# A change to a kernel

A Trainium2 kernel in raw Bass. Each change is traced through the code before it is run; then its result is given, and at the end why.

## The inputs

From the reference program:

~~~python
kernel_name = 'mk_adaln_ffn_d2_seqx_r4_22ac69'
~~~

The reference program's inputs, by name, type and shape:

~~~text
x: float32 [8, 256, 512]
cond_2048: float32 [8, 512]
L0_cond_W_emb: float32 [512, 1024]
L0_cond_b_emb: float32 [1024]
L0_cond_g_norm: float32 [512]
L0_cond_W_qkv: float32 [512, 1536]
L0_cond_g_q: float32 [32]
L0_cond_g_k: float32 [32]
L0_cond_W_out: float32 [512, 512]
L0_ffn_w_up_q: int32 [2048, 512]
L0_ffn_w_up_scale: float32 [2048, 8]
L0_ffn_b_up: float32 [2048]
L0_ffn_w_up_lora_a: float32 [512, 16]
L0_ffn_w_up_lora_b: float32 [16, 2048]
L0_ffn_w_down_q: int32 [512, 2048]
L0_ffn_w_down_scale: float32 [512, 32]
L0_ffn_b_down: float32 [512]
L0_ffn_w_down_lora_a: float32 [2048, 16]
L0_ffn_w_down_lora_b: float32 [16, 512]
L1_cond_coupling: float32 [512, 512]
L1_cond_bias: float32 [512]
L1_ffn_Wr: float32 [512, 8]
L1_ffn_Wg: float32 [8, 512, 352]
L1_ffn_Wu: float32 [8, 512, 352]
L1_ffn_Wd: float32 [8, 352, 512]
L1_ffn_Sg: float32 [512, 1408]
L1_ffn_Su: float32 [512, 1408]
L1_ffn_Sd: float32 [1408, 512]
L1_ffn_Wsg: float32 [512, 1]
~~~

## The kernel

This version passes the check below. Parts that the changes do not touch are left out, as marked.

~~~python
import concourse.bass as bass
from concourse import mybir
from contextlib import ExitStack
F32, F16, BF16, I32 = mybir.dt.float32, mybir.dt.float16, mybir.dt.bfloat16, mybir.dt.int32
ALU = mybir.AluOpType
ACT = mybir.ActivationFunctionType
AX = mybir.AxisListType
P = 128
B, T, N = 8, 256, 512
NC = N // P
HEADS, DH = 16, 32
HPC = P // DH
H0 = 2048
HC = H0 // P
QBLOCK = 64
R = 16
PIECE = 1024
PIECES = 2 * NC * H0 // PIECE
DT, EPSILON, ALPHA, BETA, CLAMP = 0.01, 0.08, 0.7, 0.8, 20.0
def layer0(nc, dram, xs):
    ctx = ExitStack()
    with ctx:
        sb = lambda n, s, d=F32: ctx.enter_context(nc.sbuf_tensor(n, s, d))
        sem = lambda n: ctx.enter_context(nc.semaphore(n))
        w_emb = sb("w_emb", [P, NC, 2 * N])
        early = w_emb[:].rearrange("p c n -> p (c n)")
        qk = early[:, 0:2 * NC * T].rearrange("p (c a t) -> p c a t", a=2, t=T)
        pr = early[:, 2048:3072].rearrange("p (u a t) -> p u a t", u=2, a=2)
        prT = early[:, 3072:4096].rearrange("p (u a t) -> p u a t", u=2, a=2)
# ... lines 30 to 54 left out
        rs = sb("rs", [P, 2, T])
        nmax = sb("nmax", [P, 2, 2])
        psum_e = sb("psum_e", [P, HEADS, 2])
        rinv = sb("rinv", [P, HEADS, 2])
        late = sb("late", [P, 3 * NC * T])
        o = late[:, 0:1024].rearrange("p (a n) -> p a n", a=2)
        oT = late[:, 1024:2048].rearrange("p (c t) -> p c t", c=NC)
        x1 = late[:, 2048:3072].rearrange("p (c t) -> p c t", c=NC)
        lora_up, lora_dn = late[0:R, 0:N + H0], late[32:32 + R, 0:N + H0]
        bank = [ctx.enter_context(nc.psum_tensor(f"l0bank{i}", [P, 512], F32)) for i in range(8)]
        G, Rb, Ob, D = bank[0:2], bank[2:4], bank[4:6], bank[6:8]
        names = ("x_in xs_in emb_in qkv_in codes0 codes1 lora vec_in eye mm_ss mm_lora a_sqx a_rstd a_sq a_hr a_v a_exp a_up "
                 "p_nrm p_qk p_hr p_v p_s p_t p_pv p_ot p_wo p_up p_dn d_xn d_qk d_max d_pt d_o d_ot d_x1 d_x2 chain achain amps gch wo_in stage scaled").split()
        S = {n: sem("l0_" + n) for n in names}
        block = ctx.enter_context(nc.Block())
        xv = xs[:, 0:NC * B * T].rearrange("p (c b t) -> p c b t", c=NC, b=B)
        codes_in = [S["codes0"], S["codes1"]]
        RELUS = HC // 2
        def ffn_schedule():
            heads, n = [], 4
            for h in range(HEADS):
                k = 2 if h < 12 else 1
                heads.append(list(range(n, n + k)))
                n += k
            assert n == 2 * HC
            return [0, 1], [2, 3], heads
        ffn_first, ffn_second, ffn_heads = ffn_schedule()
        @block.sync
        def _(sp):
            sp.dma_start(vecs[:, 0:62], dram["vecs"]).then_inc(S["vec_in"], 16)
            sp.dma_start(b_dn[:], dram["b_dn"]).then_inc(S["vec_in"], 16)
            sp.dma_start(b_scan[:], dram["b_scan"]).then_inc(S["vec_in"], 16)
            sp.dma_start(w_emb[:], dram["w_emb"]).then_inc(S["emb_in"], 16)
            for half, factors in enumerate((lora_up, lora_dn)):
                sp.dma_start(factors, dram["lora"][half]).then_inc(S["lora"], 16)
            for h in range(PIECES):
                u = h % 2
                if h >= 2:
                    sp.wait_ge(S["stage"], h - 1)
                if h < PIECES // 2:
                    cols = slice(h % 2 * PIECE, h % 2 * PIECE + PIECE)
                    sp.dma_start(codes[u], dram["up_q"][:, h // 2, cols]).then_inc(codes_in[u], 16)
                    for half in range(2):
                        sp.dma_start(scales[u][half * 64:half * 64 + 64, :],
                                     dram["up_s"][2 * (h // 2) + half, cols].partition_broadcast(64)).then_inc(codes_in[u], 16)
                else:
                    hc = 2 * (h - PIECES // 2)
                    sp.dma_start(codes[u], dram["dn_q"][:, hc:hc + 2, :].rearrange("p a n -> p (a n)")).then_inc(codes_in[u], 16)
                    for a in range(2):
                        for half in range(2):
                            sp.dma_start(scales[u][half * 64:half * 64 + 64, a * N:(a + 1) * N],
                                         dram["dn_s"][2 * (hc + a) + half].partition_broadcast(64)).then_inc(codes_in[u], 16)
                if h == 3:
                    sp.dma_start(w_out[:], dram["w_out"]).then_inc(S["wo_in"], 16)
        @block.gpsimd
        def _(pl):
            pl.memset(ones[:], 1.0).then_inc(S["gch"], 1)
            pl.memset(ident[:], 0.0).then_inc(S["gch"], 1)
            pl.memset(headones[:], 1.0).then_inc(S["gch"], 1)
            pl.memset(eps, 1e-6).then_inc(S["gch"], 1)
            pl.wait_ge(S["gch"], 4)
            pl.affine_select(out=ident[:], in_=ident[:], compare_op=ALU.not_equal, fill=1.0, base=0,
                             pattern=[[-1, P]], channel_multiplier=1).then_inc(S["gch"], 1)
            hv = headones[:].rearrange("p (h d) -> p h d", d=DH)
            pl.affine_select(out=hv, in_=hv, compare_op=ALU.is_ge, fill=0.0, base=0,
                             pattern=[[-DH, HPC], [0, DH]], channel_multiplier=1).then_inc(S["gch"], 1)
            pl.wait_ge(S["gch"], 6)
            pl.affine_select(out=hv, in_=hv, compare_op=ALU.is_ge, fill=0.0, base=DH - 1,
                             pattern=[[DH, HPC], [0, DH]], channel_multiplier=-1).then_inc(S["eye"], 1)
        @block.scalar
        def _(act):
            act.dma_start(xv[:, :, 0, :], dram["x"][:, :, 0, :]).then_inc(S["x_in"], 16)
            act.dma_start(w_qkv[:], dram["w_qkv"]).then_inc(S["qkv_in"], 16)
            act.dma_start(xv[:, :, 1:, :], dram["x"][:, :, 1:, :]).then_inc(S["xs_in"], 16)
            act.wait_ge(S["eye"], 1)
            act.wait_ge(S["vec_in"], 48)
            act.wait_ge(S["x_in"], 16)
            nc.scalar.preload_act_table_set("natural_log_exp_and_others")
            def relu(n, j):
                act.wait_ge(S["p_up"], n * RELUS + j + 1)
                for i in range(2):
                    ins = act.activation(hid[:, 2 * j + i, :], D[j % 2][:, i * T:(i + 1) * T], ACT.Relu, bias=b_up[:, 2 * j + i:2 * j + i + 1])
                ins.then_inc(S["a_up"], 1)
            def batch(b, ffn):
                act.activation(sq[:], xv[:, :, bass.ds(b, 1), :].rearrange("p c o t -> p c (o t)"), ACT.Square).then_inc(S["a_sqx"], 1)
                act.wait_ge(S["p_nrm"], b + 1)
                act.activation(rs[:, 0, :], Rb[0][:, 0:T], ACT.Ln, scale=1.0 / N, bias=eps).then_inc(S["achain"], 1)
                act.wait_ge(S["achain"], b * 5 + 1)
                act.activation(rs[:, 1, :], rs[:, 0, :], ACT.Exp, scale=-0.5).then_inc(S["a_rstd"], 1)
                def square(c):
                    act.wait_ge(S["p_qk"], b * NC + c + 1)
                    act.activation(sqh[:, c % 2], G[c % 2][:].rearrange("p (a t) -> p a t", a=2), ACT.Square).then_inc(S["a_sq"], 1)
                square(0)
                for c in range(NC):
                    if c + 1 < NC:
                        square(c + 1)
                    act.wait_ge(S["p_hr"], b * NC + c + 1)
                    act.activation(rh[:, c % 2], Rb[c % 2][:].rearrange("p (a t) -> p a t", a=2), ACT.Ln, scale=1.0 / DH, bias=eps).then_inc(S["achain"], 1)
                    act.wait_ge(S["achain"], b * 5 + 2 + c)
                    act.activation(rh[:, c % 2], rh[:, c % 2], ACT.Exp, scale=-0.5).then_inc(S["a_hr"], 1)
                for i in range(2):
                    act.wait_ge(S["p_v"], b * 2 + i + 1)
                    act.activation(v[:, i, :], Ob[i][:], ACT.Copy).then_inc(S["a_v"], 1)
                if ffn:
                    relu(b - 1, 0)
                    relu(b - 1, 1)
                for h in range(HEADS):
                    if ffn and h:
                        for part in ffn_heads[h - 1]:
                            if part < HC and part % 2:
                                relu(b - 1, part // 2)
                    act.wait_ge(S["d_max"], b * HEADS + h + 1)
                    for qc in range(2):
                        ins = act.activation(pr[:, h % 2, qc, :], G[h % 2][:, qc * T:(qc + 1) * T], ACT.Exp,
                                             bias=nmax[:, h % 2, qc:qc + 1], accum_out=psum_e[:, h, qc:qc + 1])
                    ins.then_inc(S["a_exp"], 1)
            batch(0, False)
            act.wait_ge(S["xs_in"], 16)
            with act.Fori(1, B) as b:
                batch(b, True)
            for j in range(RELUS):
                relu(B - 1, j)
# ... lines 177 to 317 left out
        def _(dve):
            count = [0]
            def link(ins, at=None):
                count[0] += 1
                ins.then_inc(S["chain"], 1)
                dve.wait_ge(S["chain"], count[0] if at is None else at + count[0])
# ... lines 324 to 329 left out
            dve.scalar_tensor_tensor(g_q, g_q, DH ** -0.5, g_k, ALU.mult, ALU.mult).then_inc(S["amps"], 1)
            base = count[0]
            KD = 2
# ... lines 333 to 336 left out
                dve.scalar_tensor_tensor(scales[u], codes[u], 7.5, scales[u], ALU.subtract, ALU.mult).then_inc(S["scaled"], 1)
# ... lines 338 to 346 left out
            def second(n, i):
                dve.wait_ge(S["p_dn"], n * 2 + i + 1)
                for c in (2 * i, 2 * i + 1):
                    slot = xv[:, c, bass.ds(n, 1), :].rearrange("p o t -> p (o t)")
                    ins = dve.scalar_tensor_tensor(slot, D[i][:, (c % 2) * T:(c % 2 + 1) * T], bias2[:, c:c + 1], slot, ALU.add, ALU.add)
                ins.then_inc(S["d_x2"], 1)
            def batch(b, ffn):
                count[0] = 0
                at = base + b * KD
                xb = xv[:, :, bass.ds(b, 1), :].rearrange("p c o t -> p c (o t)")
                dve.wait_ge(S["a_rstd"], b + 1)
                link(dve.tensor_tensor(xn[:], xb, rs[:, 1:2, :].to_broadcast([P, NC, T]), ALU.mult), at)
                for c in range(NC):
                    ins = dve.tensor_scalar(xn[:, c, :], xn[:, c, :], amp[:, c, bass.ds(b, 1)], ss[:, NC + c, bass.ds(b, 1)], ALU.mult, ALU.add)
                ins.then_inc(S["d_xn"], 1)
                for c in range(NC):
                    dve.wait_ge(S["a_hr"], b * NC + c + 1)
                    dve.scalar_tensor_tensor(qk[:, c, 0, :], G[c % 2][:, 0:T], g_q, rh[:, c % 2, 0, :], ALU.mult, ALU.mult)
                    dve.tensor_tensor(qk[:, c, 1, :], G[c % 2][:, T:2 * T], rh[:, c % 2, 1, :], ALU.mult).then_inc(S["d_qk"], 1)
                def row_max(h):
                    dve.wait_ge(S["p_s"], b * HEADS + h + 1)
                    dve.tensor_reduce(nmax[:, h % 2, :], G[h % 2][:].rearrange("p (a t) -> p a t", a=2), AX.X, ALU.max, negate=True).then_inc(S["d_max"], 1)
                row_max(0)
                for h in range(HEADS):
                    if h + 1 < HEADS:
                        if h >= 1:
                            dve.wait_ge(S["a_exp"], b * HEADS + h)
                        row_max(h + 1)
                    dve.wait_ge(S["p_t"], b * HEADS + h + 1)
                    dve.tensor_copy(prT[:, h % 2].rearrange("p a t -> p (a t)"), Rb[h % 2][:]).then_inc(S["d_pt"], 1)
                    if not ffn:
                        restore(h)
                    elif h == HEADS - 2:
                        second(b - 1, 0)
                dve.wait_ge(S["a_exp"], (b + 1) * HEADS)
                link(dve.reciprocal(rinv[:], psum_e[:]), at)
                dve.wait_ge(S["p_pv"], b + 1)
                for qc in range(2):
                    ins = dve.tensor_tensor(o[:, qc, :].rearrange("p (h d) -> p h d", d=DH), Ob[qc][:].rearrange("p (h d) -> p h d", d=DH),
                                            rinv[:, :, qc:qc + 1].to_broadcast([P, HEADS, DH]), ALU.mult)
                ins.then_inc(S["d_o"], 1)
                if ffn:
                    second(b - 1, 1)
                for i in range(2):
                    dve.wait_ge(S["p_ot"], b * 2 + i + 1)
                    dve.tensor_copy(oT[:, 2 * i:2 * i + 2, :].rearrange("p a t -> p (a t)"), D[i][:]).then_inc(S["d_ot"], 1)
                for i in range(2):
                    dve.wait_ge(S["p_wo"], b * 2 + i + 1)
                    if i == 0:
                        dve.wait_ge(S["d_ot"], b * 2 + 2)
                    dve.tensor_tensor(x1[:, 2 * i:2 * i + 2, :].rearrange("p a t -> p (a t)"), G[i][:], oT[:, 2 * i:2 * i + 2, :].rearrange("p a t -> p (a t)"), ALU.add).then_inc(S["d_x1"], 1)
                assert count[0] == KD
            batch(0, False)
            with dve.Fori(1, B) as b:
                batch(b, True)
            for i in range(2):
                second(B - 1, i)
E1, F1, FS = 8, 352, 1408
LANES = P // E1
TE = F1 // LANES
TS = FS // P
TILES = TE + TS
G = 32
NG = T // G
GT = G * B
W = NC * B
RK = [DT / 2, DT / 2, DT, DT / 6]
SHIFT = 2.0 ** 13
def linear_terms():
    import numpy as np
    q, p, d, q2, q3, q4 = np.eye(6)
    e = EPSILON * BETA
    p2 = p + DT / 2 * e * (q - p)
    p3 = p + DT / 2 * e * (q2 - p2)
    p4 = p + DT * e * (q3 - p3)
    rows = [q + RK[0] * (d - p / BETA), q + RK[1] * (d - p2 / BETA), q + RK[2] * (d - p3 / BETA),
            (-q + q2 + 2 * q3 + q4) / 3 + RK[3] * (d - p4 / BETA),
            (-p + p2 + 2 * p3 + p4) / 3 + RK[3] * e * (q4 - p4)]
    return np.array(rows)
def layer1(nc, dram, xs, out):
    ctx = ExitStack()
    with ctx:
        sb = lambda n, s, d=F32: ctx.enter_context(nc.sbuf_tensor(n, s, d))
        sem = lambda n: ctx.enter_context(nc.semaphore(n))
        cT = sb("cT", [P, NC, N])
        chi = sb("chi", [P, NC, N], F16)
        clo = sb("clo", [P, NC, N], F16)
        kp = sb("kp", [P, 8])
        b_scan = sb("b_scan1", [P, NC])
# ... lines 436 to 442 left out
        cq, cp, cd = (sb(n, [P, 5, W]) for n in ("coef_q", "coef_p", "coef_d"))
        c2 = sb("coef2", [P, 3, W]); c3 = sb("coef3", [P, 2, W]); c4 = sb("coef4", [P, 2, W])
        A = [sb(f"lin{u}", [P, 5, W]) for u in range(2)]
        md, mp_ = (sb(n, [P, 5, W]) for n in ("from_drive", "from_p"))
        mq = sb("from_q", [P, 4, W])
        ms, ms3, ms4 = (sb(n, [P, r, W]) for n, r in (("from_q2", 3), ("from_q3", 2), ("from_q4", 2)))
        zeros = sb("zeros", [P, 512], BF16)
        trace = sb("trace", [P, NC, G, B])
        qg = sb("qg", [P, NC, GT])
        wgu = sb("wgu", [P, 2, 2, NC, P])
        wd = sb("wd", [P, 2, N])
        wr = sb("wr", [P, NC, E1 + 1])
        ident = sb("ident1", [P, P])
        lanes = sb("lanes", [P, E1])
        rt = sb("rt", [P, 2, E1 + 1]); top = sb("top", [P, 2, 8]); topi = sb("topi", [P, 2, 8], mybir.dt.uint32); topf = sb("topf", [P, 2, 8])
        ex = sb("ex", [P, 2, E1 + 1]); es = sb("es", [P, 2, 4]); msk = sb("msk", [P, 2, 2, E1]); wide = sb("wide", [P, 2, 2, P])
        neg = sb("neg", [P, 2])
        gates = sb("gates", [P, 2, GT])
        sg = sb("sg", [P, GT]); ha = sb("ha", [P, GT]); hb = sb("hb", [P, GT]); hg = sb("hg", [P, 2, GT])
        oo = sb("oo", [P, NC, G, B])
        pscan = ctx.enter_context(nc.psum_tensor("pscan", [P, NC, 2, B], F32))
        pg = ctx.enter_context(nc.psum_tensor("pg", [P, 512], F32))
        pu = ctx.enter_context(nc.psum_tensor("pu", [P, 512], F32))
        pd = [ctx.enter_context(nc.psum_tensor(f"pd{i}", [P, 512], F32)) for i in range(2)]
        pr_ = ctx.enter_context(nc.psum_tensor("prouter", [P, 512], F32))
        names = ("cin vin eye par mx kps scale_rdy linit coef th_ready t32_ready sq_ready tl_ready ic_ready q_ready clip_ready pclip_ready e_ready "
                 "traced lin_ready copied dchain pchain wg0 wg1 wd0 wd1 up_done dn_done gate_done sg_ready ha_ready hb_ready hid_ready fin out_ready stored "
                 "spseq plseq dveseq rt_mm rt_max rt_exp rt_wide rt_tr gates_ready rchain rachain").split()
        S = {n: sem("l1_" + n) for n in names}
        wsem = [S["wg0"], S["wg1"]]; dsem = [S["wd0"], S["wd1"]]
        block = ctx.enter_context(nc.Block())
        v3 = lambda ap: ap.rearrange("p (c b) -> p c b", b=B)
        xv = xs[:, 0:NC * B * T].rearrange("p (c b t) -> p c b t", c=NC, b=B)
        def drive(t):
            return xs[:, bass.ds(t, NC * B * T)].rearrange("p (c b t) -> p c b t", c=NC, b=B)[:, :, :, 0]
        coefs = linear_terms()
        def walk(eng, before, step, after):
            with eng.Fori(0, G // 2) as i:
                for u in range(2):
                    step(None, i, u, 2 * i + u, True, False)
            with eng.Fori(0, NG - 1) as seg:
                before(seg)
                for u in range(2):
                    step(seg, 0, u, G + seg * G + u, True, True)
                with eng.Fori(1, G // 2) as i:
                    for u in range(2):
                        step(seg, i, u, G + seg * G + 2 * i + u, True, True)
                after(seg)
            before(NG - 1)
            for u in range(2):
                step(NG - 1, 0, u, None, False, True)
            with eng.Fori(1, G // 2) as i:
                for u in range(2):
                    step(NG - 1, i, u, None, False, True)
            after(NG - 1)
        def is_first(i, u):
            return isinstance(i, int) and i == 0 and u == 0
        def gate_row(i, u):
            return (i * 3) // 32 if u else (i * 3 - 3) // 32
        @block.sync
        def _(sp):
            sp.dma_start(cT[:], dram["coupling"]).then_inc(S["cin"], 16)
            sp.dma_start(b_scan[:], dram["b_scan"]).then_inc(S["vin"], 16)
            sp.dma_start(wr[:], dram["w_router"]).then_inc(S["vin"], 16)
            sp.dma_start(state[0][:], dram["cond"]).then_inc(S["vin"], 16)
            sp.dma_start(qraw[:], dram["cond"]).then_inc(S["vin"], 16)
            def load(tile, slot, done):
                sp.wait_ge(S["up_done"], done)
                sp.sem_inc(S["spseq"], 1)
                sp.dma_start(wgu[:, slot].rearrange("p a c f -> p (a c f)"),
                             dram["w_tiles"][bass.ds(tile, 1), :, 0:2 * N].rearrange("o p n -> (o p) n")).then_inc(wsem[slot], 16)
                sp.wait_ge(S["dn_done"], done)
                sp.sem_inc(S["spseq"], 1)
                sp.dma_start(wd[:, slot, :],
                             dram["w_tiles"][bass.ds(tile, 1), :, 2 * N:3 * N].rearrange("o p n -> (o p) n")).then_inc(dsem[slot], 16)
            with sp.Fori(0, NG) as seg:
                done = seg * TILES + 2
                load(0, 0, done)
                load(1, 1, done - 1)
                with sp.Fori(1, G // 2) as i:
                    for u in range(2):
                        load(2 * i + u, u, done + 2 * i + u - 1)
                load(TILES - 1, 0, done + TILES - 2)
                sp.wait_ge(S["out_ready"], seg * NC + NC + 1)
                sp.sem_inc(S["spseq"], 1)
                sp.dma_start(out[:, :, bass.ds(seg * G, G), :], oo[:]).then_inc(S["stored"], 16)
            sp.wait_ge(S["stored"], 16 * (NG + 1))
        @block.gpsimd
        def _(pl):
# ... lines 532 to 551 left out
            K = 7
            def next_linear(t, u, k, at, pclips):
                dv = drive(t).unsqueeze(1).to_broadcast([P, 5, NC, B])
                pl.tensor_tensor(md[:].rearrange("p r (c b) -> p r c b", b=B), dv, cd[:].rearrange("p r (c b) -> p r c b", b=B), ALU.mult).then_inc(S["pchain"], 1)
                pl.wait_ge(S["pclip_ready"], pclips)
                pl.tensor_tensor(mp_[:], rows(pst[:], 5), cp[:], ALU.mult).then_inc(S["pchain"], 1)
                pl.wait_ge(S["pchain"], at + k + 2)
                pl.tensor_tensor(A[u][:], md[:], mp_[:], ALU.add).then_inc(S["lin_ready"], 1)
                pl.wait_ge(S["lin_ready"], t + 1)
                pl.sem_inc(S["plseq"], 1)
            next_linear(0, 0, 0, 0, 1)
            def step(seg, i, u, t, scan, tile):
# ... lines 564 to 567 left out
                pl.tensor_tensor(mq[:], rows(state[0][:], 4), cq[:, 1:5, :], ALU.mult).then_inc(S["pchain"], 1)
# ... lines 569 to 571 left out
                pl.tensor_tensor(ms[:], rows(state[1][:], 3), c2[:], ALU.mult).then_inc(S["pchain"], 1)
                pl.wait_ge(S["e_ready"], t * 3 + 1)
                pl.sem_inc(S["plseq"], 1)
                pl.wait_ge(S["pchain"], at + 2)
                pl.tensor_tensor(A[u][:, 2:5, :], A[u][:, 2:5, :], ms[:], ALU.add).then_inc(S["e_ready"], 1)
                pl.wait_ge(S["q_ready"], t * 4 + 3)
                pl.tensor_tensor(ms3[:], rows(state[2][:], 2), c3[:], ALU.mult).then_inc(S["pchain"], 1)
                pl.wait_ge(S["e_ready"], t * 3 + 2)
                pl.sem_inc(S["plseq"], 1)
                pl.wait_ge(S["pchain"], at + 3)
                pl.tensor_tensor(A[u][:, 3:5, :], A[u][:, 3:5, :], ms3[:], ALU.add).then_inc(S["pchain"], 1)
                pl.wait_ge(S["q_ready"], t * 4 + 4)
                pl.sem_inc(S["plseq"], 1)
                pl.wait_ge(S["pchain"], at + 4)
                pl.tensor_tensor(ms4[:], rows(state[3][:], 2), c4[:], ALU.mult).then_inc(S["pchain"], 1)
                pl.wait_ge(S["pchain"], at + 5)
                pl.tensor_tensor(A[u][:, 3:5, :], A[u][:, 3:5, :], ms4[:], ALU.add).then_inc(S["e_ready"], 1)
                pl.wait_ge(S["e_ready"], t * 3 + 3)
                pl.sem_inc(S["plseq"], 1)
# ... lines 591 to 593 left out
        def _(act):
            act.wait_ge(S["scale_rdy"], 1)
            nc.scalar.preload_act_table_set("exp_and_others")
            def step(seg, i, u, t, scan, tile):
                for s in range(4):
                    if scan:
                        src = qraw if s == 0 else state[s]
                        act.wait_ge(S["q_ready"], t * 4 + s + 1)
                        act.activation(th[:, :, 0, :], v3(src[:]), ACT.Tanh).then_inc(S["th_ready"], 1)
                        act.activation(t32[:], src[:], ACT.Tanh).then_inc(S["t32_ready"], 1)
                        if s == 0:
                            act.wait_ge(S["clip_ready"], t + 1)
                        act.activation(sq[:], state[s][:], ACT.Square).then_inc(S["sq_ready"], 1)
                    if tile and s == 2:
                        silu(seg * TILES + 2 * i + u)
            def silu(n):
                act.wait_ge(S["gate_done"], n + 1)
                act.activation(sg[:], pg[:, 0:GT], ACT.Tanh, scale=0.5).then_inc(S["sg_ready"], 1)
            def before(seg):
                act.wait_ge(S["traced"], seg * G + G)
                act.wait_ge(S["up_done"], seg * TILES + 2)
                act.activation(qg[:], trace[:].rearrange("p c t b -> p c (t b)"), ACT.Copy).then_inc(S["copied"], 1)
                act.wait_ge(S["rt_max"], seg + 1)
                for c in range(2):
                    act.activation(ex[:, c, 0:E1], rt[:, c, 0:E1], ACT.Exp, bias=neg[:, c:c + 1], accum_out=es[:, c, 0:1])
                    ins = act.activation(ex[:, c, E1:E1 + 1], rt[:, c, E1:E1 + 1], ACT.Exp, scale=-1.0)
                ins.then_inc(S["rt_exp"], 1)
            walk(act, before, step, lambda seg: silu(seg * TILES + TILES - 1))
        @block.tensor
        def _(pe):
            mm = nc.tensor.matmul
            pe.wait_ge(S["eye"], 2)
            pe.wait_ge(S["vin"], 64)
            pe.wait_ge(S["scale_rdy"], 1)
            pe.wait_ge(S["coef"], 1)
            pe.sem_inc(S["up_done"], 2)
            pe.sem_inc(S["dn_done"], 2)
            def gate(slot, n, ks):
                if 0 in ks:
                    pe.wait_ge(wsem[slot], 16 * loads(slot, n))
                    pe.wait_ge(S["ha_ready"], n[0] * TILES + n[1] + 1)
                for k in ks:
                    ins = mm(pg[:, 0:GT], wgu[:, slot, 0, k, :], qg[:, k, :], start=(k == 0), stop=(k == NC - 1))
                if NC - 1 in ks:
                    ins.then_inc(S["gate_done"], 1)
            def up(slot, n, ks):
                if 0 in ks:
                    pe.wait_ge(S["hb_ready"], n[0] * TILES + n[1] + 1)
                for k in ks:
                    ins = mm(pu[:, 0:GT], wgu[:, slot, 1, k, :], qg[:, k, :], start=(k == 0), stop=(k == NC - 1))
                if NC - 1 in ks:
                    ins.then_inc(S["up_done"], 1)
            def down(slot, seg, j, dloads, ms_):
                if 0 in ms_:
                    pe.wait_ge(S["hid_ready"], seg * TILES + j + 1)
                    pe.wait_ge(dsem[slot], dloads)
                for m in ms_:
                    ins = mm(pd[m // 2][:, (m % 2) * GT:(m % 2 + 1) * GT], wd[:, slot, m * P:(m + 1) * P], hg[:, slot, :],
                             start=False, stop=False, skip_group_check=True)
                if NC - 1 in ms_:
                    ins.then_inc(S["dn_done"], 1)
            def loads(slot, n):
                seg, i = n[0], n[2]
                return seg * (17 if slot == 0 else 16) + i + 1
            def down_loads(u, seg, i):
                return 16 * (seg * 17 + i + 1) if u else 16 * (seg * 16 + i)
            def step(seg, i, u, t, scan, tile):
                if tile:
                    n = (seg, 2 * i + u, i)
# ... lines 663 to 682 left out
            def before(seg):
                pe.wait_ge(S["copied"], seg + 1)
                for c in range(2):
                    for k in range(NC):
                        ins = mm(pr_[:, 16 * c:16 * c + E1 + 1], qg[:, k, c * P:(c + 1) * P], wr[:, k, :], start=(k == 0), stop=(k == NC - 1))
                ins.then_inc(S["rt_mm"], 1)
                pe.wait_ge(S["out_ready"], seg * NC + 1)
                for i in range(2):
                    mm(pd[i][:], zeros[:, 0:P], zeros[:], start=True, stop=False, skip_group_check=True)
                pe.wait_ge(S["rt_wide"], seg + 1)
                for r in range(2):
                    for c in range(2):
                        ins = nc.tensor.transpose(pr_[:, r * GT + c * P:r * GT + (c + 1) * P], wide[:, c, r, :], ident[:])
                ins.then_inc(S["rt_tr"], 1)
# ... lines 697 to 704 left out
        def _(dve):
            setup = [0]
            def link(ins):
                setup[0] += 1
                ins.then_inc(S["rchain"], 1)
                dve.wait_ge(S["rchain"], setup[0])
            dve.wait_ge(S["cin"], 16)
            dve.tensor_reduce(kp[:, 0:1], cT[:].rearrange("p c n -> p (c n)"), AX.X, ALU.max, apply_absolute_value=True).then_inc(S["mx"], 1)
            dve.wait_ge(S["par"], 1)
            link(dve.tensor_scalar(kp[:, 1:2], kp[:, 1:2], 2.0 ** -100, None, ALU.max))
            ki = kp[:].bitcast(I32)
            link(dve.tensor_scalar(ki[:, 2:3], ki[:, 1:2], 0x7F800000, None, ALU.bitwise_and))
            link(dve.reciprocal(kp[:, 3:4], kp[:, 2:3]))
            link(dve.tensor_scalar(kp[:, 3:4], kp[:, 3:4], SHIFT, None, ALU.mult))
            for s in range(4):
                link(dve.tensor_scalar(kp[:, 4 + s:5 + s], kp[:, 2:3], RK[s] / SHIFT, None, ALU.mult))
            link(dve.tensor_scalar(chi[:], cT[:], kp[:, 3:4], None, ALU.mult))
            link(dve.scalar_tensor_tensor(clo[:], cT[:], kp[:, 3:4], chi[:], ALU.mult, ALU.subtract))
            dve.wait_ge(S["vin"], 64)
            link(dve.tensor_scalar(unshift[:], b_scan[:], -1.0, ALPHA / BETA, ALU.mult, ALU.add))
            dve.tensor_scalar(pst[:], state[0][:], BETA, ALPHA, ALU.mult, ALU.subtract).then_inc(S["pclip_ready"], 1)
            dve.sem_inc(S["scale_rdy"], 1)
            dve.sem_inc(S["q_ready"], 1)
            dve.sem_inc(S["clip_ready"], 1)
            dve.sem_inc(S["ha_ready"], 1)
            dve.sem_inc(S["hb_ready"], 1)
            dve.sem_inc(S["out_ready"], 1)
            dve.sem_inc(S["stored"], 16)
            K = 13
            def step(seg, i, u, t, scan, tile):
                k = [0]
                def chain(ins):
                    k[0] += 1
                    ins.then_inc(S["dchain"], 1)
                    dve.wait_ge(S["dchain"], t * K + k[0])
                for s in range(4):
                    bulk = tile and not is_first(i, u)
                    if bulk and not scan and s < 2:
                        (hidden_up, hidden_gate)[s](seg, 2 * i + u - 1, 1 - u, gate_row(i, u))
                    if scan:
                        nxt = state[s + 1] if s < 3 else qraw
                        dve.wait_ge(S["t32_ready"], t * 4 + s + 1)
                        dve.tensor_tensor(th[:, :, 1, :], v3(t32[:]), th[:, :, 0, :], ALU.subtract).then_inc(S["tl_ready"], 1)
                        dve.wait_ge(S["sq_ready"], t * 4 + s + 1)
                        chain(dve.scalar_tensor_tensor(cub[:], sq[:], -3.0, state[s][:], ALU.add, ALU.mult))
                        if s == 0:
                            chain(dve.scalar_tensor_tensor(base[:], cub[:], -RK[s] / 3, state[0][:], ALU.mult, ALU.add))
                            dve.wait_ge(S["lin_ready"], t + 1)
                            chain(dve.tensor_tensor(base[:], base[:], A[u][:, 0, :], ALU.add))
                            if bulk:
# ... lines 755 to 760 left out
                        if s == 3:
                            dve.tensor_scalar(pst[:], A[u][:, 4, :], BETA * CLAMP - ALPHA, -BETA * CLAMP - ALPHA, ALU.min, ALU.max).then_inc(S["pclip_ready"], 1)
                        dve.wait_ge(S["ic_ready"], t * 4 + s + 1)
                        chain(dve.scalar_tensor_tensor(v3(part[:]), pscan[:, :, 1, :], kp[:, 4 + s:5 + s], v3(base[:]), ALU.mult, ALU.add))
                        dve.scalar_tensor_tensor(v3(nxt[:]), pscan[:, :, 0, :], kp[:, 4 + s:5 + s], v3(part[:]), ALU.mult, ALU.add).then_inc(S["q_ready"], 1)
                        if s == 3:
                            dve.wait_ge(S["q_ready"], t * 4 + 5)
                            dve.tensor_scalar(state[0][:], qraw[:], CLAMP, -CLAMP, ALU.min, ALU.max).then_inc(S["clip_ready"], 1)
                            dve.tensor_scalar(trace[:, :, bass.ds(2 * i + u, 1), :].rearrange("p c o b -> p c (o b)"), v3(qraw[:]), CLAMP, -CLAMP, ALU.min, ALU.max).then_inc(S["traced"], 1)
                    if tile and s == 2:
                        act_gate(seg * TILES + 2 * i + u)
            def act_gate(n):
                dve.wait_ge(S["sg_ready"], n + 1)
                dve.scalar_tensor_tensor(ha[:], sg[:], 1.0, pg[:, 0:GT], ALU.add, ALU.mult).then_inc(S["ha_ready"], 1)
            def hidden_up(seg, j, slot, row):
                n = seg * TILES + j
                dve.wait_ge(S["up_done"], n + 3)
                dve.wait_ge(S["ha_ready"], n + 2)
                dve.tensor_tensor(hb[:], ha[:], pu[:, 0:GT], ALU.mult).then_inc(S["hb_ready"], 1)
            def hidden_gate(seg, j, slot, row):
                n = seg * TILES + j
                dve.wait_ge(S["hb_ready"], n + 2)
                dve.wait_ge(S["dn_done"], n + 2 if isinstance(j, int) and j == 0 else n + 1)
                g = gates[:, bass.ds(row, 1), :].rearrange("p o t -> p (o t)") if not isinstance(row, int) else gates[:, row, :]
                dve.tensor_tensor(hg[:, slot, :], hb[:], g, ALU.mult).then_inc(S["hid_ready"], 1)
            RL = 10
            def before(seg):
                k = [0]
                base_ = setup[0]
                def chain(ins, wait=True):
                    k[0] += 1
                    ins.then_inc(S["rchain"], 1)
                    if wait:
                        dve.wait_ge(S["rchain"], base_ + seg * RL + k[0])
                dve.wait_ge(S["copied"], seg + 1)
                dve.wait_ge(S["rt_mm"], seg + 1)
                chain(dve.tensor_copy(rt[:], pr_[:, 0:32].rearrange("p (c e) -> p c e", c=2)[:, :, 0:E1 + 1]))
                dve.sem_inc(S["dveseq"], 1)
                for c in range(2):
                    ins = dve.max(top[:, c, :], rt[:, c, 0:E1])
                chain(ins)
                dve.sem_inc(S["dveseq"], 1)
                for c in range(2):
                    dve.max_index(topi[:, c, :], top[:, c, :], rt[:, c, 0:E1])
                dve.tensor_scalar(neg[:], top[:, :, 0:1].rearrange("p c o -> p (c o)"), -1.0, None, ALU.mult).then_inc(S["rt_max"], 1)
                dve.wait_ge(S["rt_max"], seg + 1)
                chain(dve.tensor_copy(topf[:], topi[:]))
                for c in range(2):
                    ins = dve.tensor_scalar(msk[:, c, 0, :], lanes[:], topf[:, c, 0:1], None, ALU.is_equal)
                chain(ins)
                for c in range(2):
                    ins = dve.scalar_tensor_tensor(msk[:, c, 1, :], lanes[:], topf[:, c, 1:2], msk[:, c, 0, :], ALU.is_equal, ALU.add)
                chain(ins)
                dve.wait_ge(S["rt_exp"], seg + 1)
                chain(dve.tensor_scalar(es[:, :, 1:2], es[:, :, 0:1], 2.0, None, ALU.mult), False)
                chain(dve.tensor_scalar(es[:, :, 2:3], ex[:, :, E1:E1 + 1], 1.0, 2.0, ALU.add, ALU.mult))
                chain(dve.reciprocal(es[:, :, 1:3], es[:, :, 1:3]))
                for c in range(2):
                    ins = dve.scalar_tensor_tensor(msk[:, c, 0, :], msk[:, c, 1, :], es[:, c, 1:2], ex[:, c, 0:E1], ALU.mult, ALU.mult)
                chain(ins)
                for c in range(2):
                    dve.tensor_copy(wide[:, c, 0, :].rearrange("p (e r) -> p e r", r=LANES), msk[:, c, 0, :].unsqueeze(2).to_broadcast([P, E1, LANES]))
                    ins = dve.tensor_copy(wide[:, c, 1, :], es[:, c, 2:3].to_broadcast([P, P]))
                ins.then_inc(S["rt_wide"], 1)
                dve.wait_ge(S["rt_tr"], seg + 1)
                chain(dve.tensor_copy(gates[:].rearrange("p a t -> p (a t)"), pr_[:]))
                dve.sem_inc(S["dveseq"], 1)
                assert k[0] == RL, k
            def after(seg):
                hidden_up(seg, TILES - 2, 1, 1)
                hidden_gate(seg, TILES - 2, 1, 1)
                act_gate(seg * TILES + TILES - 1)
                hidden_up(seg, TILES - 1, 0, 1)
                hidden_gate(seg, TILES - 1, 0, 1)
                dve.wait_ge(S["dn_done"], seg * TILES + TILES + 2)
                dve.wait_ge(S["stored"], 16 * seg + 16)
                for c in range(NC):
                    dve.scalar_tensor_tensor(oo[:, c], pd[c // 2][:, (c % 2) * GT:(c % 2 + 1) * GT].rearrange("p (t b) -> p t b", b=B), unshift[:, c:c + 1],
                                             xv[:, c, :, bass.ds(seg * G, G)].rearrange("p b t -> p t b"), ALU.add, ALU.add).then_inc(S["out_ready"], 1)
            walk(dve, before, step, after)
def build(nc, dram, out):
    with nc.sbuf_tensor("xs", [P, NC * B * T + T], F32) as xs:
        layer0(nc, dram, xs)
        layer1(nc, dram, xs, out)
def arranged(inputs, np):
    g = lambda n: np.asarray(inputs[n])
    rows = lambda a: a.reshape(a.shape[0] // P, P, *a.shape[1:])
    part = lambda a: np.moveaxis(rows(a), 0, 1)
    up_q, dn_q = g("L0_ffn_w_up_q").T, g("L0_ffn_w_down_q").T
    a = {
        "x": np.ascontiguousarray(part(g("x").transpose(2, 0, 1))),
        "w_emb": part(g("L0_cond_W_emb")), "w_qkv": part(g("L0_cond_W_qkv")), "w_out": part(g("L0_cond_W_out")),
        "up_q": part(up_q), "dn_q": part(dn_q), "up_s": g("L0_ffn_w_up_scale").T, "dn_s": g("L0_ffn_w_down_scale").T,
        "lora": np.stack([np.concatenate([g("L0_ffn_w_up_lora_a").T, g("L0_ffn_w_up_lora_b")], 1),
                          np.concatenate([g("L0_ffn_w_down_lora_a").T, g("L0_ffn_w_down_lora_b")], 1)]),
        "vecs": np.concatenate([part(g("cond_2048").T).reshape(P, NC * B), part(g("L0_cond_b_emb")), part(g("L0_cond_g_norm")),
                                part(g("L0_ffn_b_up")), np.tile(g("L0_cond_g_q"), HPC)[:, None], np.tile(g("L0_cond_g_k"), HPC)[:, None]], 1),
        "b_dn": part(g("L0_ffn_b_down")), "b_scan": part(g("L1_cond_bias")),
    }
    def columns(e, s):
        mixed = g(e).reshape(E1, N, TE, LANES).transpose(2, 1, 0, 3).reshape(TE, NC, P, P)
        shared = g(s).reshape(NC, P, TS, P).transpose(2, 0, 1, 3)
        return np.concatenate([mixed, shared], 0).transpose(0, 2, 1, 3).reshape(TILES, P, N)
    down = np.concatenate([g("L1_ffn_Wd").reshape(E1, TE, LANES, N).transpose(1, 0, 2, 3).reshape(TE, P, N), g("L1_ffn_Sd").reshape(TS, P, N)], 0)
    a["w_tiles"] = np.concatenate([columns("L1_ffn_Wg", "L1_ffn_Sg"), columns("L1_ffn_Wu", "L1_ffn_Su"), down], 2)
    a["coupling"] = part(g("L1_cond_coupling").T)
    a["cond"] = part(g("cond_2048").T).reshape(P, W)
    a["w_router"] = part(np.concatenate([g("L1_ffn_Wr"), g("L1_ffn_Wsg")], 1))
    return {k: np.ascontiguousarray(v) for k, v in a.items()}
def kernel(**inputs):
# ... lines 871 to 875 left out
    arrays, dram = {}, {}
    for name, a in arranged(inputs, _np).items():
        arrays[f"in_{name}"] = a
        dram[name] = nc.dram_tensor(f"in_{name}", a.shape, _mybir.dt.from_np(a.dtype), kind="ExternalInput").ap()
    out = nc.dram_tensor("out", (P, NC, T, B), _mybir.dt.float32, kind="ExternalOutput").ap()
# ... lines 881 to 884 left out
~~~

## The check

Each version is built for the chip and then run in the instruction-level simulator with its race detector on. The run must end, and the outputs must be finite and agree with the reference within bounds. A version can fail by a data race, a semaphore race, a deadlock, NaN or inf, wrong values, a read of memory that it has not written, or a refusal by the build. The simulator fills memory that was never written with NaN and refuses most reads of bytes that still belong to an earlier tile. The race detector takes semaphore waits and drains, with what follows from them, as order. Queue order serves between TensorE's matmuls and transposes, except in the row-tile case below; on another engine it does not order a compute instruction's write after an earlier compute instruction's read, whatever the distance. It also counts as data races, when nothing orders them, two engines on one PSUM bank and 32-partition quadrant, reads included; two matmuls from different row tiles of one tiling mode into one bank and quadrant; and two Pool instructions in which different Q7 cores both read or both write the same 16 partitions, the cores being counted from each operand's start partition. A wait on an engine's compute instruction covers its earlier compute instructions. Most reads of SBUF or PSUM bytes last written under another tensor's name are refused, padding included.

## Change 1, to the kernel above

~~~diff
--- before.py
+++ after.py
@@ -6,6 +6,12 @@
 ACT = mybir.ActivationFunctionType
 AX = mybir.AxisListType
 P = 128
+E1, F1, FS = 8, 352, 1408
+LANES = P // E1
+TE = F1 // LANES
+TS = FS // P
+TILES = TE + TS
+Q_BITS = 8
 B, T, N = 8, 256, 512
 NC = N // P
 HEADS, DH = 16, 32
@@ -17,7 +23,7 @@
 PIECE = 1024
 PIECES = 2 * NC * H0 // PIECE
 DT, EPSILON, ALPHA, BETA, CLAMP = 0.01, 0.08, 0.7, 0.8, 20.0
-def layer0(nc, dram, xs):
+def layer0(nc, dram, xs, wk, w_split):
     ctx = ExitStack()
     with ctx:
         sb = lambda n, s, d=F32: ctx.enter_context(nc.sbuf_tensor(n, s, d))
@@ -61,14 +67,17 @@
         oT = late[:, 1024:2048].rearrange("p (c t) -> p c t", c=NC)
         x1 = late[:, 2048:3072].rearrange("p (c t) -> p c t", c=NC)
         lora_up, lora_dn = late[0:R, 0:N + H0], late[32:32 + R, 0:N + H0]
+        half_in = [sb(f"half_in{a}", [P, N]) for a in range(2)]
+        half_out = [sb(f"half_out{a}", [P, 2, N], F16) for a in range(2)]
         bank = [ctx.enter_context(nc.psum_tensor(f"l0bank{i}", [P, 512], F32)) for i in range(8)]
         G, Rb, Ob, D = bank[0:2], bank[2:4], bank[4:6], bank[6:8]
         names = ("x_in xs_in emb_in qkv_in codes0 codes1 lora vec_in eye mm_ss mm_lora a_sqx a_rstd a_sq a_hr a_v a_exp a_up "
-                 "p_nrm p_qk p_hr p_v p_s p_t p_pv p_ot p_wo p_up p_dn d_xn d_qk d_max d_pt d_o d_ot d_x1 d_x2 chain achain amps gch wo_in stage scaled").split()
+                 "p_nrm p_qk p_hr p_v p_s p_t p_pv p_ot p_wo p_up p_dn d_xn d_qk d_max d_pt d_o d_ot d_x1 d_x2 chain achain amps gch wo_in stage scaled half_in0 half_in1 half_out0 half_out1 half_read half_split gmax seq plseq plmul summed").split()
         S = {n: sem("l0_" + n) for n in names}
         block = ctx.enter_context(nc.Block())
         xv = xs[:, 0:NC * B * T].rearrange("p (c b t) -> p c b t", c=NC, b=B)
         codes_in = [S["codes0"], S["codes1"]]
+        half_loaded, half_stored = [S["half_in0"], S["half_in1"]], [S["half_out0"], S["half_out1"]]
         RELUS = HC // 2
         def ffn_schedule():
             heads, n = [], 4
@@ -106,8 +115,28 @@
                                          dram["dn_s"][2 * (hc + a) + half].partition_broadcast(64)).then_inc(codes_in[u], 16)
                 if h == 3:
                     sp.dma_start(w_out[:], dram["w_out"]).then_inc(S["wo_in"], 16)
+            def load_half(tile, a, reads):
+                sp.wait_ge(S["half_read"], reads)
+                sp.sem_inc(S["seq"], 1)
+                sp.dma_start(half_in[a][:], dram["w_tiles"][bass.ds(tile, 1), :, a * N:(a + 1) * N].rearrange("o p n -> (o p) n")).then_inc(half_loaded[a], 16)
+            with sp.Fori(0, TILES) as tile:
+                for a in range(2):
+                    load_half(tile, a, 2 * tile + a + 1)
+            with sp.Fori(0, TILES) as tile:
+                for a in range(2):
+                    load_half(tile, a, 2 * TILES + 2 * tile + a + 1)
+                for a in range(2):
+                    sp.wait_ge(S["half_split"], 2 * tile + a + 1)
+                    sp.sem_inc(S["seq"], 1)
+                    sp.dma_start(w_split[bass.ds(tile, 1), :, a * 2 * N:(a + 1) * 2 * N].rearrange("o p n -> (o p) n"),
+                                 half_out[a][:].rearrange("p h n -> p (h n)")).then_inc(half_stored[a], 16)
+            for a in range(2):
+                sp.wait_ge(half_stored[a], 16 * TILES + 16)
         @block.gpsimd
         def _(pl):
+            pl.sem_inc(S["half_read"], 2)
+            for a in range(2):
+                pl.sem_inc(half_stored[a], 16)
             pl.memset(ones[:], 1.0).then_inc(S["gch"], 1)
             pl.memset(ident[:], 0.0).then_inc(S["gch"], 1)
             pl.memset(headones[:], 1.0).then_inc(S["gch"], 1)
@@ -121,6 +150,50 @@
             pl.wait_ge(S["gch"], 6)
             pl.affine_select(out=hv, in_=hv, compare_op=ALU.is_ge, fill=0.0, base=DH - 1,
                              pattern=[[DH, HPC], [0, DH]], channel_multiplier=-1).then_inc(S["eye"], 1)
+            bound, size = half_out[0][:].rearrange("p h n -> p (h n)").bitcast(F32), half_out[1][:].rearrange("p h n -> p (h n)").bitcast(F32)
+            pl.memset(bound, 0.0).then_inc(S["summed"], 1)
+            with pl.Fori(0, TILES) as tile:
+                for a in range(2):
+                    n = 2 * tile + a
+                    pl.wait_ge(half_loaded[a], 16 * tile + 16)
+                    pl.wait_ge(S["summed"], n + 1)
+                    pl.sem_inc(S["plseq"], 1)
+                    pl.tensor_scalar(size, half_in[a][:], 0.0, 2.0, ALU.max, ALU.mult).then_inc(S["plmul"], 1)
+                    pl.wait_ge(S["plmul"], n + 1)
+                    pl.tensor_tensor(size, size, half_in[a][:], ALU.subtract).then_inc(S["half_read"], 1)
+                    pl.wait_ge(S["half_read"], n + 3)
+                    pl.tensor_tensor(bound, bound, size, ALU.add).then_inc(S["summed"], 1)
+            pl.wait_ge(S["summed"], 2 * TILES + 1)
+            steps = [0]
+            def link(ins):
+                steps[0] += 1
+                ins.then_inc(S["gmax"], 1)
+                pl.wait_ge(S["gmax"], steps[0])
+            width = N // 2
+            while width >= 1:
+                one, other = bound[:, 0:width], bound[:, width:2 * width]
+                link(pl.tensor_tensor(one, one, other, ALU.subtract))
+                link(pl.tensor_scalar(one, one, 0.0, None, ALU.max))
+                link(pl.tensor_tensor(one, one, other, ALU.add))
+                width //= 2
+            link(pl.tensor_copy(wk[:, 2:3], bound[:, 0:1]))
+            link(pl.partition_all_reduce(wk[:, 2:3], wk[:, 2:3], P, bass.bass_isa.ReduceOp.max))
+            link(pl.tensor_scalar(wk[:, 2:3], wk[:, 2:3], 2.0 ** -100, None, ALU.max))
+            ki = wk[:].bitcast(I32)
+            link(pl.tensor_scalar(ki[:, 2:3], ki[:, 2:3], 2.0 ** -23, None, ALU.mult))
+            link(pl.tensor_scalar(ki[:, 0:1], ki[:, 2:3], -2.0 ** 23, float((254 + 13) << 23), ALU.mult, ALU.add))
+            link(pl.tensor_scalar(ki[:, 1:2], ki[:, 2:3], 2.0 ** 23, float((13 + Q_BITS) << 23), ALU.mult, ALU.subtract))
+            with pl.Fori(0, TILES) as tile:
+                for a in range(2):
+                    pl.wait_ge(half_loaded[a], 16 * (TILES + tile) + 16)
+                    pl.wait_ge(half_stored[a], 16 * tile + 16)
+                    pl.sem_inc(S["plseq"], 1)
+                    pl.tensor_scalar(half_out[a][:, 0, :], half_in[a][:], wk[:, 0:1], None, ALU.mult)
+                    pl.tensor_scalar(half_in[a][:], half_in[a][:], wk[:, 0:1], None, ALU.mult).then_inc(S["plmul"], 1)
+                    pl.wait_ge(S["plmul"], 2 * TILES + 2 * tile + a + 1)
+                    pl.tensor_tensor(half_out[a][:, 1, :], half_in[a][:], half_out[a][:, 0, :], ALU.subtract).then_inc(S["half_split"], 1)
+                    pl.wait_ge(S["half_split"], 2 * tile + a + 1)
+                    pl.sem_inc(S["half_read"], 1)
         @block.scalar
         def _(act):
             act.dma_start(xv[:, :, 0, :], dram["x"][:, :, 0, :]).then_inc(S["x_in"], 16)
@@ -401,11 +474,6 @@
                 batch(b, True)
             for i in range(2):
                 second(B - 1, i)
-E1, F1, FS = 8, 352, 1408
-LANES = P // E1
-TE = F1 // LANES
-TS = FS // P
-TILES = TE + TS
 G = 32
 NG = T // G
 GT = G * B
@@ -423,7 +491,7 @@
             (-q + q2 + 2 * q3 + q4) / 3 + RK[3] * (d - p4 / BETA),
             (-p + p2 + 2 * p3 + p4) / 3 + RK[3] * e * (q4 - p4)]
     return np.array(rows)
-def layer1(nc, dram, xs, out):
+def layer1(nc, dram, xs, wk, w_split, out):
     ctx = ExitStack()
     with ctx:
         sb = lambda n, s, d=F32: ctx.enter_context(nc.sbuf_tensor(n, s, d))
@@ -449,7 +517,8 @@
         zeros = sb("zeros", [P, 512], BF16)
         trace = sb("trace", [P, NC, G, B])
         qg = sb("qg", [P, NC, GT])
-        wgu = sb("wgu", [P, 2, 2, NC, P])
+        qh = sb("qh", [P, 2, NC, GT], F16)
+        wgu = sb("wgu", [P, 2, 2, 2, NC, P], F16)
         wd = sb("wd", [P, 2, N])
         wr = sb("wr", [P, NC, E1 + 1])
         ident = sb("ident1", [P, P])
@@ -466,7 +535,7 @@
         pd = [ctx.enter_context(nc.psum_tensor(f"pd{i}", [P, 512], F32)) for i in range(2)]
         pr_ = ctx.enter_context(nc.psum_tensor("prouter", [P, 512], F32))
         names = ("cin vin eye par mx kps scale_rdy linit coef th_ready t32_ready sq_ready tl_ready ic_ready q_ready clip_ready pclip_ready e_ready "
-                 "traced lin_ready copied dchain pchain wg0 wg1 wd0 wd1 up_done dn_done gate_done sg_ready ha_ready hb_ready hid_ready fin out_ready stored "
+                 "traced lin_ready copied q_high q_low dchain pchain wg0 wg1 wd0 wd1 up_done dn_done gate_done sg_ready ha_ready hb_ready hid_ready fin out_ready stored "
                  "spseq plseq dveseq rt_mm rt_max rt_exp rt_wide rt_tr gates_ready rchain rachain").split()
         S = {n: sem("l1_" + n) for n in names}
         wsem = [S["wg0"], S["wg1"]]; dsem = [S["wd0"], S["wd1"]]
@@ -509,8 +578,8 @@
             def load(tile, slot, done):
                 sp.wait_ge(S["up_done"], done)
                 sp.sem_inc(S["spseq"], 1)
-                sp.dma_start(wgu[:, slot].rearrange("p a c f -> p (a c f)"),
-                             dram["w_tiles"][bass.ds(tile, 1), :, 0:2 * N].rearrange("o p n -> (o p) n")).then_inc(wsem[slot], 16)
+                sp.dma_start(wgu[:, slot].rearrange("p a h c f -> p (a h c f)"),
+                             w_split[bass.ds(tile, 1), :, :].rearrange("o p n -> (o p) n")).then_inc(wsem[slot], 16)
                 sp.wait_ge(S["dn_done"], done)
                 sp.sem_inc(S["spseq"], 1)
                 sp.dma_start(wd[:, slot, :],
@@ -608,10 +677,11 @@
                         silu(seg * TILES + 2 * i + u)
             def silu(n):
                 act.wait_ge(S["gate_done"], n + 1)
-                act.activation(sg[:], pg[:, 0:GT], ACT.Tanh, scale=0.5).then_inc(S["sg_ready"], 1)
+                act.activation(sg[:], pg[:, 0:GT], ACT.Tanh, scale=wk[:, 3:4]).then_inc(S["sg_ready"], 1)
             def before(seg):
                 act.wait_ge(S["traced"], seg * G + G)
                 act.wait_ge(S["up_done"], seg * TILES + 2)
+                act.activation(qh[:, 0], trace[:].rearrange("p c t b -> p c (t b)"), ACT.Copy, scale=2.0 ** Q_BITS).then_inc(S["q_high"], 1)
                 act.activation(qg[:], trace[:].rearrange("p c t b -> p c (t b)"), ACT.Copy).then_inc(S["copied"], 1)
                 act.wait_ge(S["rt_max"], seg + 1)
                 for c in range(2):
@@ -628,19 +698,24 @@
             pe.wait_ge(S["coef"], 1)
             pe.sem_inc(S["up_done"], 2)
             pe.sem_inc(S["dn_done"], 2)
+            def split_product(dst, slot, a, ks):
+                for k in ks:
+                    for w, q in ((0, 0), (0, 1), (1, 0)):
+                        ins = mm(dst[:, 0:GT], wgu[:, slot, a, w, k, :], qh[:, q, k, :],
+                                 start=(k == 0 and w == q), stop=(k == NC - 1 and w == 1))
+                return ins
             def gate(slot, n, ks):
                 if 0 in ks:
                     pe.wait_ge(wsem[slot], 16 * loads(slot, n))
                     pe.wait_ge(S["ha_ready"], n[0] * TILES + n[1] + 1)
-                for k in ks:
-                    ins = mm(pg[:, 0:GT], wgu[:, slot, 0, k, :], qg[:, k, :], start=(k == 0), stop=(k == NC - 1))
+                    pe.wait_ge(S["q_low"], n[0] + 1)
+                ins = split_product(pg, slot, 0, ks)
                 if NC - 1 in ks:
                     ins.then_inc(S["gate_done"], 1)
             def up(slot, n, ks):
                 if 0 in ks:
                     pe.wait_ge(S["hb_ready"], n[0] * TILES + n[1] + 1)
-                for k in ks:
-                    ins = mm(pu[:, 0:GT], wgu[:, slot, 1, k, :], qg[:, k, :], start=(k == 0), stop=(k == NC - 1))
+                ins = split_product(pu, slot, 1, ks)
                 if NC - 1 in ks:
                     ins.then_inc(S["up_done"], 1)
             def down(slot, seg, j, dloads, ms_):
@@ -723,6 +798,7 @@
             dve.wait_ge(S["vin"], 64)
             link(dve.tensor_scalar(unshift[:], b_scan[:], -1.0, ALPHA / BETA, ALU.mult, ALU.add))
             dve.tensor_scalar(pst[:], state[0][:], BETA, ALPHA, ALU.mult, ALU.subtract).then_inc(S["pclip_ready"], 1)
+            link(dve.tensor_scalar(wk[:, 3:4], wk[:, 1:2], 0.5, None, ALU.mult))
             dve.sem_inc(S["scale_rdy"], 1)
             dve.sem_inc(S["q_ready"], 1)
             dve.sem_inc(S["clip_ready"], 1)
@@ -776,13 +852,13 @@
                 n = seg * TILES + j
                 dve.wait_ge(S["up_done"], n + 3)
                 dve.wait_ge(S["ha_ready"], n + 2)
-                dve.tensor_tensor(hb[:], ha[:], pu[:, 0:GT], ALU.mult).then_inc(S["hb_ready"], 1)
+                dve.scalar_tensor_tensor(hb[:], pu[:, 0:GT], wk[:, 1:2], ha[:], ALU.mult, ALU.mult).then_inc(S["hb_ready"], 1)
             def hidden_gate(seg, j, slot, row):
                 n = seg * TILES + j
                 dve.wait_ge(S["hb_ready"], n + 2)
                 dve.wait_ge(S["dn_done"], n + 2 if isinstance(j, int) and j == 0 else n + 1)
                 g = gates[:, bass.ds(row, 1), :].rearrange("p o t -> p (o t)") if not isinstance(row, int) else gates[:, row, :]
-                dve.tensor_tensor(hg[:, slot, :], hb[:], g, ALU.mult).then_inc(S["hid_ready"], 1)
+                dve.scalar_tensor_tensor(hg[:, slot, :], hb[:], wk[:, 1:2], g, ALU.mult, ALU.mult).then_inc(S["hid_ready"], 1)
             RL = 10
             def before(seg):
                 k = [0]
@@ -792,6 +868,9 @@
                     ins.then_inc(S["rchain"], 1)
                     if wait:
                         dve.wait_ge(S["rchain"], base_ + seg * RL + k[0])
+                dve.wait_ge(S["q_high"], seg + 1)
+                dve.wait_ge(S["up_done"], seg * TILES + 2)
+                dve.scalar_tensor_tensor(qh[:, 1], trace[:].rearrange("p c t b -> p c (t b)"), 2.0 ** Q_BITS, qh[:, 0], ALU.mult, ALU.subtract).then_inc(S["q_low"], 1)
                 dve.wait_ge(S["copied"], seg + 1)
                 dve.wait_ge(S["rt_mm"], seg + 1)
                 chain(dve.tensor_copy(rt[:], pr_[:, 0:32].rearrange("p (c e) -> p c e", c=2)[:, :, 0:E1 + 1]))
@@ -839,9 +918,10 @@
                                              xv[:, c, :, bass.ds(seg * G, G)].rearrange("p b t -> p t b"), ALU.add, ALU.add).then_inc(S["out_ready"], 1)
             walk(dve, before, step, after)
 def build(nc, dram, out):
-    with nc.sbuf_tensor("xs", [P, NC * B * T + T], F32) as xs:
-        layer0(nc, dram, xs)
-        layer1(nc, dram, xs, out)
+    w_split = nc.dram_tensor("w_split", (TILES, P, 4 * N), F16, kind="Internal").ap()
+    with nc.sbuf_tensor("xs", [P, NC * B * T + T], F32) as xs, nc.sbuf_tensor("wk", [P, 4], F32) as wk:
+        layer0(nc, dram, xs, wk, w_split)
+        layer1(nc, dram, xs, wk, w_split, out)
 def arranged(inputs, np):
     g = lambda n: np.asarray(inputs[n])
     rows = lambda a: a.reshape(a.shape[0] // P, P, *a.shape[1:])
~~~

### Trace

1. The diff, in order.
 - The E1 to TILES constants move up and Q_BITS = 8 is added. TE = 352/16 = 22, TS = 11, TILES = 33.
 - layer0 gains wk and w_split, the tiles half_in[2] (F32 [128,512]) and half_out[2] (F16 [128,2,512]), and new semaphores.
 - SP gains two loops: 66 loads, then 66 loads and 66 stores to w_split.
 - Pool gains seed increments, a summing loop, a max tree with exponent arithmetic in wk, and a splitting loop.
 - layer1: qh (F16) is added and wgu becomes F16 with a high/low axis. Loads come from w_split.
 - ACT: silu scale becomes wk[:,3:4] and qh[:,0] is written.
 - PE: split_product replaces the gate and up matmuls.
 - DVE: wk[:,3:4], hb, hg and qh[:,1] change.
 - build: w_split in DRAM and wk in SBUF.

2. SP loads, first loop. Does a load overwrite a half still being read? `pl.sem_inc(S["half_read"], 2)` seeds 2. Tile 0 waits for 1 and 2, so it goes at once. Tile 1, a=0 waits for 3, reached when n=0's subtract (the last reader of half_in[0]) completes. Tile 32, a=1 waits for 66 = 2 + 64, reached after n=63 (tile 31, a=1). At loop end the count is 68. Each threshold names the same buffer's previous reader, so this closes.

3. SP second loop. Tile 0 waits for 67 and 68: n=64 and n=65, the last reads of the two buffers. Tile 1, a=0 waits for 69, the first `pl.sem_inc(S["half_read"], 1)`, which follows `pl.wait_ge(S["half_split"], 2 * tile + a + 1)`. The order of SP waits does not circle: Pool's tile t needs its loads, issued before the stores of tile t. Pool's tile 1 needs half_stored 32, which the tile 0 store supplies. The last wait, 16·33+16 = 544, equals the seed of 16 plus 33 stores. No deadlock appears.

4. Load and store completion. Does a partial DMA count satisfy a wait? Each half has its own semaphore, and a new load waits for Pool, which has already waited for the whole earlier count. The Trainium skill's DMA page says only the full 16 means all data landed; one load per semaphore is in flight, so the thresholds 16·tile+16 and 16·(33+tile)+16 are full counts.

5. Pool summing loop. `size` is written by `pl.tensor_scalar(size, half_in[a][:], 0.0, 2.0, ALU.max, ALU.mult)`, waited by plmul n+1, changed by the subtract, waited by half_read n+3, then added to bound. The first trip gives plmul 1, half_read 3, summed 2; the middle n=33 gives 34, 36, 35; the last n=65 gives 66, 68, 67. The next write of size waits for summed n+1, which is the previous add's value. Thus both the read-after-write and write-after-read pairs are waited for. The value is |x|, since 2·max(x,0) − x is |x| on both signs.

6. Max tree. Bound is 512 F32 columns, the bitcast of 1024 F16. Widths run 256 down to 1, and each of three operations is linked, so one and other never run against an open access. Bound was zeroed, so nothing unwritten is read. The final read of bound precedes linked operations, so the later write of half_out[0] is ordered.

7. Exponent arithmetic. The int32 view times 2^-23 gives the biased exponent e, rounded or truncated. ki 0 is (267−e)<<23, that is 2^(140−e); ki 1 is (e−21)<<23, that is 2^(e−148). With weights of ordinary size e is near 127 to 130 and both patterns are valid. The products are multiples of 2^23, exact in fp32. Weights are scaled by 2^(140−e) and q by 2^8; their product times 2^(e−148) is 1. Scaled weights stay at or below about 2^14, and |q| at most 20·256 = 5120, so F16 does not overflow. partition_all_reduce in place on wk[:,2:3] is linked on both sides.

8. Pool splitting loop. The instructions are:
 `pl.tensor_scalar(half_out[a][:, 0, :], half_in[a][:], wk[:, 0:1], None, ALU.mult)`
 `pl.tensor_scalar(half_in[a][:], half_in[a][:], wk[:, 0:1], None, ALU.mult).then_inc(S["plmul"], 1)`
 then `pl.wait_ge(S["plmul"], 2 * TILES + 2 * tile + a + 1)`.
 Is the second's write of half_in[a] ordered after the first's read of it? On the first trip, tile 0, a=0: the first reads all 2048 bytes per partition of half_in[0] and carries no increment; the second writes the same 2048 bytes. Nothing stands between them, neither wait nor drain. The plmul wait for 67 comes after the second, so it orders the subtract but not this pair. The earlier half_loaded and half_stored waits precede both.
 The check states that queue order on an engine other than TensorE does not order a write after an earlier read. The GPSIMD page says completion gates what waits on the semaphore and does not hold back the next Pool instruction. The pair is therefore unordered, and it recurs on all 66 trips. By contrast the phase of step 5 has a wait at each such reuse.

9. The subtract's inputs: the scaled half_in comes from the plmul instruction, and half_out[:,0] from an earlier one that this wait covers. The store waits for half_split. The layout a, h, c, f of w_split equals that of wgu, and 4·512 columns match 2·2·4·128.

10. layer1. ACT writes qh[:,0] after up_done seg·33+2, hence after the last segment's PE readers. DVE waits q_high seg+1 and the same up_done before qh[:,1]. Gate waits q_low. At seg=0 these are up_done 2 (seeded) and q_high 1; at seg=7, 233 and 8. The trace read on DVE is followed by rchain waits, on later DVE instructions, before the next trace write. wk[:,3:4] is linked before scale_rdy, which ACT awaits.

11. split_product: start is true only for k=0, w=q=0, and stop for k=3, w=1. Twelve matmuls go to one bank with F16 on both sides. hb and hg each multiply by wk[:,1:2] once, removing the two scales carried by pu and by pg through ha. Each has at most one PSUM tensor input. Those operands are legal.

12. Space: layer0 grows by 8 KiB and layer1 by 4 KiB (qh), while wgu remains 16 KiB; omitted allocations prevent a total.

13. Weighing: loops, counts, scales and layer1 handovers close. The splitting loop's in-place scaling overwrites half_in behind an unwaited Pool read, on every schedule and from its first trip. The forecast is a data race on half_in[0].

Verdict before the run: it fails with a data race (chance of passing: 8 in 100).

### Result

The version passed the check.

## Why change 1 passed

A near version was refused by the build:

~~~text
AssertionError: tensor_scalar on nc.gpsimd: op0=bitwise_and and op1=bypass must each be one of bypass, add, subtract, mult, max, min, is_equal, is_gt, is_ge, is_le, is_lt, the Pool engine's TENSOR_SCALAR op set (neuron-cc: NCC_IXCG966 "Instruction engine check failed (Pool)"; a bit-vector op pair is a Vector-engine-only form there, NCC_IBIR766). not_equal and the bit-vector ops run on nc.vector.tensor_scalar; divide, pow, mod and abs_max on neither engine's tensor_scalar
  line 959, in kernel: build(nc, dram, out)
  line 921, in build: layer0(nc, dram, xs, wk, w_split)
  line 135, in layer0: @block.gpsimd
[cut]
~~~

From that version to this one:

~~~diff
--- before.py
+++ after.py
@@ -159,5 +159,7 @@
                     pl.wait_ge(S["summed"], n + 1)
                     pl.sem_inc(S["plseq"], 1)
-                    pl.tensor_scalar(size.bitcast(I32), half_in[a][:].bitcast(I32), 0x7FFFFFFF, None, ALU.bitwise_and).then_inc(S["half_read"], 1)
+                    pl.tensor_scalar(size, half_in[a][:], 0.0, 2.0, ALU.max, ALU.mult).then_inc(S["plmul"], 1)
+                    pl.wait_ge(S["plmul"], n + 1)
+                    pl.tensor_tensor(size, size, half_in[a][:], ALU.subtract).then_inc(S["half_read"], 1)
                     pl.wait_ge(S["half_read"], n + 3)
                     pl.tensor_tensor(bound, bound, size, ALU.add).then_inc(S["summed"], 1)
@@ -179,7 +181,7 @@
             link(pl.tensor_scalar(wk[:, 2:3], wk[:, 2:3], 2.0 ** -100, None, ALU.max))
             ki = wk[:].bitcast(I32)
-            link(pl.tensor_scalar(ki[:, 2:3], ki[:, 2:3], 0x7F800000, None, ALU.bitwise_and))
-            link(pl.tensor_scalar(ki[:, 0:1], ki[:, 2:3], -1.0, float((254 + 13) << 23), ALU.mult, ALU.add))
-            link(pl.tensor_scalar(ki[:, 1:2], ki[:, 2:3], float((13 + Q_BITS) << 23), None, ALU.subtract))
+            link(pl.tensor_scalar(ki[:, 2:3], ki[:, 2:3], 2.0 ** -23, None, ALU.mult))
+            link(pl.tensor_scalar(ki[:, 0:1], ki[:, 2:3], -2.0 ** 23, float((254 + 13) << 23), ALU.mult, ALU.add))
+            link(pl.tensor_scalar(ki[:, 1:2], ki[:, 2:3], 2.0 ** 23, float((13 + Q_BITS) << 23), ALU.mult, ALU.subtract))
             with pl.Fori(0, TILES) as tile:
                 for a in range(2):
@@ -189,5 +191,5 @@
                     pl.tensor_scalar(half_out[a][:, 0, :], half_in[a][:], wk[:, 0:1], None, ALU.mult)
                     pl.tensor_scalar(half_in[a][:], half_in[a][:], wk[:, 0:1], None, ALU.mult).then_inc(S["plmul"], 1)
-                    pl.wait_ge(S["plmul"], 2 * tile + a + 1)
+                    pl.wait_ge(S["plmul"], 2 * TILES + 2 * tile + a + 1)
                     pl.tensor_tensor(half_out[a][:, 1, :], half_in[a][:], half_out[a][:, 0, :], ALU.subtract).then_inc(S["half_split"], 1)
                     pl.wait_ge(S["half_split"], 2 * tile + a + 1)
~~~

The place most likely to break is the splitting loop. `pl.tensor_scalar(half_out[a][:, 0, :], half_in[a][:], ...)` reads half_in. The next Pool instruction scales half_in in place, and no wait stands between them.

Both cover all 128 partitions from the same start. The Trainium skill's GPSIMD page says core k starts instruction N+1 as soon as it finishes its share of N, so one core handles each partition in program order. The hazard it warns of needs a different core, and none is involved. The run passed, but this does not explain why the detector stayed silent: no message does, and the check's wording on a write after an earlier read points the other way.

The subtract's inputs have their wait: `pl.wait_ge(S["plmul"], 2 * TILES + 2 * tile + a + 1)` runs from 67 to 132, past the 66 increments of the summing loop.

The near version fell to a builder rule. It took the absolute value with `ALU.bitwise_and` on Pool; the message names `op0=bitwise_and`, which is outside Pool's tensor_scalar set. The cut traceback leaves two candidates; the first, on `size.bitcast(I32)`, is the likely one. This version uses max and mult, then subtract: 2·max(x,0) − x is |x|. The exponent mask becomes a mult by 2^-23. Every op is in the printed set.

On a chip. No chip run of this version is shown, and a pass in the simulator leaves that open.

The trace in hindsight. The forecast built on step 8 went wrong. Step 8 took "completion gates what waits on the semaphore and does not hold back the next Pool instruction" as leaving the read and the in-place write of half_in unordered. It left out the page's next statement, that a core starts N+1 only when its own share of N is finished, and never counted cores, though the check's wording gives no credit for either.

Both instructions use `half_in[a][:]` and full 128-partition outputs, so each partition stays with one core; the printed shapes show that before the run. The check's sentence about a write after an earlier read does support step 8, though no race was reported for this pair. Step 13 built its forecast on step 8.

Step 11 checked PSUM inputs, but no step tested the Pool ops against an allowed set, the point where the near version fell. Step 12 left out wk's 16 bytes per partition, and its 16 KiB for wgu is false: 2·2·4·128 F32 elements before and 2·2·2·4·128 F16 elements after are both 8 KiB per partition. The recounted semaphore values of steps 2, 3, 5 and 10 hold.

To carry over. When a Pool instruction overwrites in place what the preceding Pool instruction read, a wait or an explicit drain between them gives an order that the check counts; which Q7 core serves each partition is no such order. For arithmetic moved to Pool, check each op against the Pool op set.
